# Next-batch x split shared between GpSimd and VectorE, with the x and wq prefetch DMAs rescheduled

A Trainium2 kernel in raw Bass, reviewed for correctness before it was run.

## The reference

~~~python
import numpy as np
import jax
import jax.numpy as jnp
def _softmax(x, axis=-1):
    return jax.nn.softmax(x, axis=axis)
def _gelu(x):
    return jax.nn.gelu(x, approximate=True)
def _silu(x):
    return jax.nn.silu(x)
def _sigmoid(x):
    return jax.nn.sigmoid(x)
def _layernorm(x, axis=-1, eps=1e-5):
    m = jnp.mean(x, axis=axis, keepdims=True)
    v = jnp.var(x, axis=axis, keepdims=True)
    return (x - m) / jnp.sqrt(v + eps)
def _scatter_add(tgt, idx, src, axis=0):
    return tgt.at[idx].add(src)
def _segment_sum(src, seg, n):
    return jax.ops.segment_sum(src, seg, n)
kernel_name = 'mk_conv_seq_d1_conv_nchw512_dae8b6'
def setup_inputs(seed: int = 0):
    np.random.seed(seed)
    _w = jnp.asarray
    def _rec_inputs():
        import jax
        import jax.numpy as jnp
        _gk = jax.random.key(seed)
        x = 7.22e-05 + 1 * jax.random.normal(jax.random.fold_in(_gk, 1), (16, 512, 32, 32), jnp.float32)
        return x
    x = _rec_inputs()
    def _L0_conv_setup():
        import jax, jax.numpy as jnp
        import numpy as np
        N_HEADS = 8
        key = jax.random.key(seed)
        k1, k2, k3 = jax.random.split(key, 3)
        B, C, H, W = (16, 512, 32, 32)
        x = jax.random.normal(k1, (B, C, H, W), dtype=jnp.float32)
        w_qkv = jax.random.normal(k2, (C, 3 * C), dtype=jnp.float32) * C ** (-0.5)
        b_qkv = jnp.zeros((3 * C,), dtype=jnp.float32)
        w_proj = jax.random.normal(k3, (C, C), dtype=jnp.float32) * C ** (-0.5)
        b_proj = jnp.zeros((C,), dtype=jnp.float32)
        return {'x': x, 'w_qkv': w_qkv, 'b_qkv': b_qkv, 'w_proj': w_proj, 'b_proj': b_proj}
    _L0_conv_all = _L0_conv_setup()
    _L0_conv_in = {k: v for k, v in _L0_conv_all.items() if k in ('w_qkv', 'b_qkv', 'w_proj', 'b_proj', )}
    del _L0_conv_all
    return {
        "x": x,
        "L0_conv_w_qkv": _L0_conv_in["w_qkv"],
        "L0_conv_b_qkv": _L0_conv_in["b_qkv"],
        "L0_conv_w_proj": _L0_conv_in["w_proj"],
        "L0_conv_b_proj": _L0_conv_in["b_proj"],
    }
def reference(x, L0_conv_w_qkv, L0_conv_b_qkv, L0_conv_w_proj, L0_conv_b_proj):
    import jax
    import jax.numpy as jnp
    def _L0_conv_ref(x, w_qkv, b_qkv, w_proj, b_proj):
        import jax, jax.numpy as jnp
        import numpy as np
        N_HEADS = 8
        B, C, H, W = x.shape
        S = H * W
        d_k = C // N_HEADS
        scale = d_k ** (-0.5)
        xr = x.reshape(B, C, S).transpose(0, 2, 1)
        qkv = (xr @ w_qkv + b_qkv).reshape(B, S, N_HEADS, 3 * d_k)
        q, k, v = jnp.split(qkv, 3, axis=-1)
        attn = jnp.einsum('bihd,bjhd->bijh', q, k) * scale
        attn = jax.nn.softmax(attn, axis=2)
        out = jnp.einsum('bijh,bjhd->bihd', attn, v).reshape(B, S, N_HEADS * d_k)
        out = out @ w_proj + b_proj
        out = out.transpose(0, 2, 1).reshape(B, C, H, W)
        return out + x
    def _gn(v, G=32, eps=1e-5):
        B_, C_, H_, W_ = v.shape
        g = v.reshape(B_, G, C_ // G, H_, W_)
        m = jnp.mean(g, axis=(2, 3, 4), keepdims=True)
        s = jnp.var(g, axis=(2, 3, 4), keepdims=True)
        return ((g - m) / jnp.sqrt(s + eps)).reshape(v.shape)
    def _ln_c(v, eps=1e-6):
        m = jnp.mean(v, axis=1, keepdims=True)
        s = jnp.var(v, axis=1, keepdims=True)
        return (v - m) / jnp.sqrt(s + eps)
    def _ln_t(v, eps=1e-5):
        m = jnp.mean(v, axis=-1, keepdims=True)
        s = jnp.var(v, axis=-1, keepdims=True)
        return (v - m) / jnp.sqrt(s + eps)
    def _to_tokens(v):
        B_, C_, H_, W_ = v.shape
        return v.reshape(B_, C_, H_ * W_).transpose(0, 2, 1)
    def _from_tokens(t, like):
        B_, C_, H_, W_ = like.shape
        return t.transpose(0, 2, 1).reshape(B_, C_, H_, W_)
    x = _L0_conv_ref(x, L0_conv_w_qkv, L0_conv_b_qkv, L0_conv_w_proj, L0_conv_b_proj)
    return x
_drawn_inputs = setup_inputs
def setup_inputs(seed=0):
    import zlib
    import numpy as np
    out = dict(_drawn_inputs(seed))
    spreads = {'L0_conv_b_qkv': (0.0, 0.1), 'L0_conv_b_proj': (0.0, 0.1)}
    factors = {}
    for name, (base, spread) in spreads.items():
        noise = np.random.default_rng([zlib.crc32(name.encode()), seed]).standard_normal(out[name].shape)
        drawn = base * np.exp(spread * noise) if base else spread * noise
        out[name] = jnp.asarray(drawn.astype(out[name].dtype))
    for name, factor in factors.items():
        out[name] = (out[name] * factor).astype(out[name].dtype)
    return out
~~~

## The kernel before

This version passed the check below.

~~~python
import concourse.bass as bass
from concourse import mybir
from contextlib import ExitStack
def attention_kernel(nc, x, w_qkv, b_qkv, w_proj, b_proj, out):
    f32, f32r = mybir.dt.float32, mybir.dt.float32r
    ACT = mybir.ActivationFunctionType
    ALU = mybir.AluOpType
    AXX = mybir.AxisListType.X
    P = 128
    BATCH, C, S = x.shape
    HEADS = 8
    D = C // HEADS
    SCALE = float(D) ** -0.5
    KT = C // P
    NH = 2
    HALF = S // NH
    IT = S // P
    UNITS = HEADS * IT
    HALVES = HEADS * NH
    RING = 3
    CHUNKS = KT * NH
    MOVES = 5
    TERMS = [(k, i, j) for k in range(KT) for i, j in ((0, 0), (0, 1), (1, 0))]
    NT = len(TERMS)
    GROUP = {0: ("v", 3), 6: ("out", -8), 8: ("out", -7), 14: ("out", -6), 16: ("out", -5),
             22: ("v", 4), 24: ("v", 5), 30: ("v", 6), 32: ("v", 7),
             38: ("out", -4), 40: ("out", -3), 46: ("out", -2), 48: ("out", -1),
             54: ("v", 8), 56: ("v", 9), 62: ("v", 10)}
    for head in range(HEADS):
        for n in range(NH):
            GROUP[8 * head + 2 + 2 * n] = ("qk", 2 * (head + 2) + n)
    PER_BATCH = {"qk": 16, "v": 8, "out": 8}
    QK0, V0, MAX0 = 4, 3, 6
    V_HEADS = [0, 1, 2, 3, 6, 7, 4, 5]
    V_SLOT = [2, 3, 4, 5, 2, 3, 0, 1]
    V_FROM = (2, 0)
    X_SPLIT = {44 + c: c for c in range(CHUNKS)}
    X_LOAD = {40: (0, 1, 2)} | {42 + c: (c,) for c in range(RING, CHUNKS)}
    X_SLOT = [sum(c % RING == i for c in range(CHUNKS)) for i in range(RING)]
    OS_SPLIT = {1: (0, 0), 2: (0, 1), 3: (0, 2), 4: (0, 3), 18: (1, 0), 19: (1, 1), 20: (1, 2), 21: (1, 3)}
    RES_LOAD = {3: (0, 1), 11: (2,), 12: (3,), 35: (4,), 36: (5,), 43: (6,), 44: (7,)}
    OUT_STORE = {8: 0, 10: 1, 16: 2, 18: 3, 40: 4, 42: 5, 48: 6, 50: 7}
    W_PARTS = 5
    def x_chunk(b, c):
        k, n = c % KT, c // KT
        return x[b, k * P:(k + 1) * P, n * HALF:(n + 1) * HALF]
    def tile_of(t, b, g):
        n, m = g // KT, g % KT
        return t[b, m * P:(m + 1) * P, n * HALF:(n + 1) * HALF]
    def cols(n):
        return slice(n * HALF, (n + 1) * HALF)
    class Body:
        def __init__(self, b, first=False, final=False, drain=False):
            self.b, self.first, self.drain = b, first, drain
            self.before, self.now, self.ahead = not first, not drain, not final and not drain
        def on(self, i, per):
            return self.before if i < 0 else self.now if i < per else self.ahead
        def at(self, per, i):
            if isinstance(self.b, int):
                return per * self.b + i if per * self.b + i > 0 else None
            assert per + i > 0
            return per * self.b + i
        def slot(self, unit, e):
            sums = (unit + 2) // 4
            return 2 * unit + e + (max(1, sums) if self.first and unit >= 0 else sums)
        def sum_slot(self, half):
            return 0 if self.drain else self.slot(4 * half + 5, 1) + 1
        def group(self, unit):
            for e in range(2):
                kind, i = GROUP.get(unit - e, (None, 0))
                if kind and self.on(i, PER_BATCH[kind]):
                    return kind, i, e
            return None, 0, 0
    SLOTS = 2 * UNITS + HALVES
    def bodies(engine, body):
        body(Body(0, first=True))
        with engine.Fori(1, BATCH - 1) as b:
            body(Body(b))
        body(Body(BATCH - 1, final=True))
        body(Body(BATCH, drain=True))
    ctx = ExitStack()
    with ctx:
        def sb(name, shape, dt=f32):
            return ctx.enter_context(nc.sbuf_tensor(name, shape, dt))
        def sem(name):
            return ctx.enter_context(nc.semaphore(name))
        def dram(name, shape):
            return nc.dram_tensor(name, shape, f32, kind="Internal").ap()
        wq_d = dram("wq_d", [HEADS, P, 2, KT, P])
        wv_d = dram("wv_d", [2, P, 2, KT, 4 * D])
        max_d = dram("max_d", [NH, HALF])
        sum_d = dram("sum_d", [NH, HALF])
        rinv_d = dram("rinv_d", [NH, HALF])
        wq = [sb(f"wq{i}", [P, 2, KT, P], f32r) for i in range(2)]
        wv = sb("wv", [P, 2, KT, 4 * D], f32r)
        wp = [sb(f"wp_{s}", [P, KT, C], f32r) for s in "hl"]
        xs = [sb(f"x_{s}", [P, KT, S], f32r) for s in "hl"]
        v_hl = sb("v_hl", [P, IT, 6, P], f32r)
        k1 = [sb(f"k1_{i}", [P, S], f32r) for i in range(2)]
        k2 = [sb(f"k2_{i}", [P, S], f32r) for i in range(2)]
        q1 = [sb(f"q1_{i}", [P, S], f32r) for i in range(2)]
        q2 = sb("q2", [P, S], f32r)
        qk_h = sb("qk_h", [P, S], f32r)
        qk_l = sb("qk_l", [P, S], f32r)
        p = sb("p", [P, 4, HALF])
        p_hl = sb("p_hl", [P, 2, 4, HALF], f32r)
        p_h, p_l = p_hl[:, 0], p_hl[:, 1]
        o = sb("o", [P, KT, S])
        os_hl = sb("os_hl", [P, 2, KT, HALF], f32r)
        os_h, os_l = os_hl[:, 0], os_hl[:, 1]
        ring = [sb(f"ring{i}", [P, HALF]) for i in range(RING)]
        stage = [sb(f"stage{i}", [P, HALF]) for i in range(2)]
        tmp = sb("tmp", [P, NH, HALF])
        rinv = sb("rinv", [P, NH, HALF])
        acc_h = sb("acc_h", [P, HALF], f32r)
        acc_l = sb("acc_l", [P, HALF], f32r)
        ones = sb("ones", [P, P], f32r)
        sum_row = sb("sum_row", [P, HALF])
        s64 = [sb(f"s64_{i}", [D, 8]) for i in range(NH)]
        r64 = [sb(f"r64_{i}", [D, 8]) for i in range(NH)]
        nm = sb("nm", [P, IT], f32r)
        bqk = sb("bqk", [P, HEADS])
        bv = sb("bv", [P, KT])
        bp = sb("bp", [P, KT])
        W = 3 * C
        o_flat = o[:].rearrange("p a b -> p (a b)")
        os_flat = os_hl[:].rearrange("p i a b -> p (i a b)")
        p_hl_flat = p_hl[:].rearrange("p i a b -> p (i a b)")
        w_stage = [o_flat[:, k % 2 * W:(k % 2 + 1) * W].rearrange("p (h c) -> p h c", h=HEADS) for k in range(KT)]
        w_split = [(os_flat, p_hl_flat)[k % 2] for k in range(KT)]
        wp_stage = o_flat[:, 0:KT * C].rearrange("p (k n) -> p k n", k=KT)
        x_stage = [p[:, c, :] for c in range(4)] + [t[:] for t in ring] + [o_flat[:, 2 * W:2 * W + HALF]]
        X_FIRST = [k + n * KT for k in range(KT) for n in range(NH)]
        st = [ctx.enter_context(nc.psum_tensor(f"st{i}", [P, HALF], f32)) for i in range(RING)]
        s1 = ctx.enter_context(nc.psum_tensor("s1", [P, S], f32))
        ps_o = ctx.enter_context(nc.psum_tensor("ps_o", [P, HALF], f32))
        acc = ctx.enter_context(nc.psum_tensor("acc", [P, HALF], f32))
        ps_g = ctx.enter_context(nc.psum_tensor("ps_g", [P, HALF], f32))
        qk_banks = [ps_o, acc, st[0], st[1]]
        v_banks = [ps_g, st[2], ps_o]
        const_loaded = sem("const_loaded")
        x_staged = [sem(f"x_staged{c}") for c in range(CHUNKS)]
        w_loaded = [sem(f"w_loaded{k}") for k in range(KT)]
        wp_loaded = sem("wp_loaded")
        w_high = sem("w_high")
        w_low = sem("w_low")
        w_stored = [sem(f"w_stored{i}") for i in range(2)]
        ready = sem("ready")
        bias_done = sem("bias_done")
        wq_loaded = [sem(f"wq_loaded{i}") for i in range(2)]
        wv_loaded = sem("wv_loaded")
        x_loaded = [sem(f"x_loaded{i}") for i in range(RING)]
        x_high = sem("x_high")
        x_low = sem("x_low")
        qk_done = sem("qk_done")
        h_done = sem("h_done")
        l_done = sem("l_done")
        moved = [sem(f"moved{i}") for i in range(2)]
        q2_filled = [sem(f"q2_filled{i}") for i in range(NH)]
        s1_done = sem("s1_done")
        max_done = sem("max_done")
        max_stored = [sem(f"max_stored{i}") for i in range(NH)]
        max_loaded = [sem(f"max_loaded{i}") for i in range(NH)]
        st_done = sem("st_done")
        st_free = sem("st_free")
        pl_done = sem("pl_done")
        acc_done = sem("acc_done")
        acch_done = sem("acch_done")
        accl_done = sem("accl_done")
        row_stored = [sem(f"row_stored{i}") for i in range(NH)]
        s64_loaded = [sem(f"s64_loaded{i}") for i in range(NH)]
        recip_done = sem("recip_done")
        recip_stored = [sem(f"recip_stored{i}") for i in range(NH)]
        rinv_loaded = [sem(f"rinv_loaded{i}") for i in range(4)]
        pv_done = sem("pv_done")
        half_moved = sem("half_moved")
        half_done = sem("half_done")
        norm_done = sem("norm_done")
        v_done = sem("v_done")
        vh_done = sem("vh_done")
        vl_done = sem("vl_done")
        osh_done = sem("osh_done")
        osl_done = sem("osl_done")
        prod_done = sem("prod_done")
        out_ready = sem("out_ready")
        res_loaded = [sem(f"res_loaded{i}") for i in range(2)]
        stored = [sem(f"stored{i}") for i in range(2)]
        def w_parts(k):
            qk = [w_split[k][:, s * HEADS * P:(s + 1) * HEADS * P].rearrange("p (h c) -> p h c", h=HEADS)
                  for s in range(2)]
            v = [w_split[k][:, 2 * HEADS * P + s * C:2 * HEADS * P + (s + 1) * C].rearrange("p (h d) -> p h d", h=HEADS)
                 for s in range(2)]
            return [([t[:, :, 0:D] for t in qk], w_stage[k][:, :, 0:D], SCALE),
                    ([t[:, :, D:P] for t in qk], w_stage[k][:, :, D:P], 1.0)] + [
                    ([t[:, to:to + count, :] for t in v],
                     w_stage[k][:, V_HEADS[to]:V_HEADS[to] + count, P:P + D], 1.0)
                    for to, count in ((0, 4), (4, 2), (6, 2))]
        def v_place(i):
            half, pair = i // 4 % 2, i % 4
            return v_hl[:, 2 * pair:2 * pair + 2, V_FROM[half]:V_FROM[half] + 4, :]
        def half_rows(half):
            at = half // 2 % 2 * D
            return slice(at, at + D), slice(D - at, P - at)
        block = ctx.enter_context(nc.Block())
        @block.sync
        def _(sp):
            def move_head(head):
                i = head % 2
                for dst, src in ((k1[i][0:D, :], qk_h[D:P, :]), (q1[i][0:D, :], qk_h[0:D, :]),
                                 (k1[i][D:P, :], qk_h[D:P, :]), (q1[i][D:P, :], qk_l[0:D, :]),
                                 (k2[i][D:P, :], qk_l[D:P, :])):
                    sp.dma_start(dst.bitcast(f32), src.bitcast(f32)).then_inc(moved[i], 16)
            def fill_q2(head, n):
                sp.dma_start(q2[D:P, cols(n)].bitcast(f32), q1[head % 2][0:D, cols(n)].bitcast(f32)
                             ).then_inc(q2_filled[n], 16)
            def store_max(n):
                sp.dma_start(max_d[n].rearrange("(p t) -> p t", p=P), nm[:, 4 * n:4 * n + 4].bitcast(f32)
                             ).then_inc(max_stored[n], 16)
            def load_max(n):
                sp.dma_start(q2[0:1, cols(n)].bitcast(f32), max_d[n:n + 1, :]).then_inc(max_loaded[n], 16)
            def load_wq(head):
                sp.dma_start(wq[head % 2][:].bitcast(f32), wq_d[head % HEADS]).then_inc(wq_loaded[head % 2], 16)
            def load_wv(half):
                sp.dma_start(wv[:].bitcast(f32), wv_d[half]).then_inc(wv_loaded, 16)
            def store_w(k):
                for s in range(2):
                    qk = w_split[k][:, s * HEADS * P:(s + 1) * HEADS * P].rearrange("p (h c) -> p h c", h=HEADS)
                    v = w_split[k][:, 2 * HEADS * P + s * C:2 * HEADS * P + (s + 1) * C]
                    sp.dma_start(wq_d[:, :, s, k, :].rearrange("h p c -> p h c"), qk.bitcast(f32)
                                 ).then_inc(w_stored[k % 2], 16)
                    sp.dma_start(wv_d[:, :, s, k, :].rearrange("a p c -> p a c"),
                                 v.rearrange("p (a c) -> p a c", a=2).bitcast(f32)).then_inc(w_stored[k % 2], 16)
            for i in range(2):
                sp.sem_inc(stored[i], 16)
            sp.sem_inc(st_done, 1)
            sp.sem_inc(st_free, 1)
            for k in range(KT):
                if k >= 2:
                    sp.wait_ge(w_low, W_PARTS * (k - 1))
                sp.dma_start(w_stage[k], w_qkv[k * P:(k + 1) * P, :].rearrange("p (h c) -> p h c", h=HEADS)
                             ).then_inc(w_loaded[k], 16)
                for c in (k, k + KT):
                    sp.dma_start(x_stage[c], x_chunk(0, c)).then_inc(x_staged[c], 16)
                if k >= 2:
                    store_w(k - 2)
            bq = b_qkv.rearrange("(h c) -> c h", c=3 * D)
            sp.dma_start(bqk[:], bq[0:P, :], allow_slow_non_contiguous=True).then_inc(const_loaded, 16)
            bvv = b_qkv.rearrange("(k a c) -> a c k", a=2, c=3 * D)
            for a in range(2):
                sp.dma_start(bv[a * D:(a + 1) * D, :], bvv[a, 2 * D:3 * D, :],
                             allow_slow_non_contiguous=True).then_inc(const_loaded, 16)
            sp.dma_start(bp[:], b_proj.rearrange("(m c) -> c m", c=P),
                         allow_slow_non_contiguous=True).then_inc(const_loaded, 16)
            for k in (2, 3):
                sp.wait_ge(w_low, W_PARTS * (k + 1))
                store_w(k)
            sp.dma_start(wp_stage, w_proj.rearrange("(k p) n -> p k n", p=P)).then_inc(wp_loaded, 16)
            for i in range(2):
                sp.wait_ge(w_stored[i], 16 * 4 * 2)
            load_wq(0)
            load_wq(1)
            load_wv(0)
            sp.wait_ge(l_done, 2)
            move_head(0)
            sp.wait_ge(qk_done, 2)
            load_wq(2)
            sp.wait_ge(moved[0], 16 * MOVES)
            fill_q2(0, 0)
            sp.wait_ge(max_done, 4)
            store_max(0)
            sp.wait_ge(max_stored[0], 16)
            load_max(0)
            def body(B):
                b, at = B.b, B.at
                for U in range(UNITS):
                    h, u = divmod(U, IT)
                    if u == 0 and B.now:
                        if (v := at(SLOTS, B.slot(U - 1, 1) + 1)) is not None:
                            sp.wait_ge(st_done, v)
                        else:
                            sp.wait_ge(l_done, QK0)
                        if B.on(h + 1, HEADS):
                            move_head(h + 1)
                        fill_q2(h, 1)
                    if u == 0 and B.on(h + 3, HEADS):
                        sp.wait_ge(qk_done, at(2 * HEADS, 2 * (h + 1) + 2))
                        load_wq(h + 3)
                    if u == 2 and B.now:
                        sp.wait_ge(max_done, at(UNITS, 8 * h + 8))
                        store_max(1)
                    if u == 3 and B.now:
                        sp.wait_ge(max_stored[1], at(16 * HEADS, 16 * (h + 1)))
                        load_max(1)
                    if u == 4 and B.on(h + 1, HEADS):
                        sp.wait_ge(st_done, at(SLOTS, B.slot(U - 1, 1) + 1))
                        fill_q2(h + 1, 0)
                    if u == 6 and B.on(h + 1, HEADS):
                        sp.wait_ge(max_done, at(UNITS, 8 * (h + 1) + 4))
                        store_max(0)
                    if u == 7 and B.on(h + 1, HEADS):
                        sp.wait_ge(max_stored[0], at(16 * HEADS, 16 * (h + 2)))
                        load_max(0)
                    if U % 4 == 2 and B.on(half := (U - 6) // 4, HALVES):
                        n = half % 2
                        sp.wait_ge(st_free, at(SLOTS, B.sum_slot(half) + 1))
                        sp.dma_start(sum_d[n:n + 1, :], sum_row[32 * n:32 * n + 1, :]).then_inc(row_stored[n], 16)
                    if U % 4 == 3 and B.on(half := (U - 7) // 4, HALVES):
                        n = half % 2
                        sp.wait_ge(row_stored[n], at(16 * HEADS, 16 * (half // 2 + 1)))
                        sp.dma_start(s64[n][:], sum_d[n].rearrange("(p c) -> p c", p=D)).then_inc(s64_loaded[n], 16)
                    if U % 4 == 1 and B.on(half := (U - 9) // 4, HALVES):
                        n = half % 2
                        sp.wait_ge(recip_done, at(HALVES, half + 1))
                        sp.dma_start(rinv_d[n].rearrange("(p c) -> p c", p=D), r64[n][:]).then_inc(recip_stored[n], 16)
                    if U % 4 == 2 and B.on(half := (U - 10) // 4, HALVES):
                        n = half % 2
                        rows, _ = half_rows(half)
                        sp.wait_ge(recip_stored[n], at(16 * HEADS, 16 * (half // 2 + 1)))
                        sp.dma_start(rinv[rows, n, :], rinv_d[n:n + 1, :].broadcast_to([D, HALF])
                                     ).then_inc(rinv_loaded[half % 4], 16)
                    if U == 4 and B.now:
                        sp.wait_ge(v_done, at(8, 4))
                        load_wv(1)
                    if U == 36 and B.ahead:
                        sp.wait_ge(v_done, at(8, 8))
                        load_wv(0)
                    for c in X_LOAD.get(U, ()) if B.ahead else ():
                        sp.wait_ge(x_low, at(CHUNKS, CHUNKS + max(0, c - RING + 1)))
                        sp.dma_start(ring[c % RING][:], x_chunk(b + 1, c)).then_inc(x_loaded[c % RING], 16)
                    for g in RES_LOAD.get(U, ()) if B.before else ():
                        sp.wait_ge(stored[g % 2], at(16 * KT, 16 * (g // 2) + 16 - 16 * KT))
                        sp.dma_start(stage[g % 2][:], tile_of(x, b - 1, g)).then_inc(res_loaded[g % 2], 16)
                    if U in OUT_STORE and B.before:
                        g = OUT_STORE[U]
                        sp.wait_ge(out_ready, at(8, g + 1 - 8))
                        sp.dma_start(tile_of(out, b - 1, g), stage[g % 2][:]).then_inc(stored[g % 2], 16)
            bodies(sp, body)
            for i in range(2):
                sp.wait_ge(stored[i], 16 * KT * BATCH + 16)
        @block.tensor
        def _(pe):
            def product(bank, left, right, terms):
                for e in terms:
                    k, i, j = TERMS[e]
                    mm = nc.tensor.matmul(bank[:], left(i, k), right(j, k), start=e == 0, stop=e == NT - 1)
                return mm
            def project_qk(bank, head, n, terms):
                return product(bank, lambda i, k: wq[head % 2][:, i, k, :],
                               lambda j, k: xs[j][:, k, cols(n)], terms)
            def project_out(bank, g, terms):
                m = g % KT
                return product(bank, lambda i, k: wp[i][:, k, m * P:(m + 1) * P],
                               lambda j, k: os_hl[:, j, k, :], terms)
            def project_v(bank, pair, tile):
                for e in range(NT):
                    k, i, j = TERMS[e]
                    at = (2 * pair + tile) * P
                    mm = nc.tensor.matmul(bank[:, tile * 4 * D:(tile + 1) * 4 * D], xs[j][:, k, at:at + P],
                                          wv[:, i, k, :], start=e == 0, stop=e == NT - 1)
                return mm
            def first_scores(head, it):
                for n in range(NH):
                    mm = nc.tensor.matmul(s1[:, cols(n)], q1[head % 2][:, it // 4 * HALF + it % 4:(it // 4 + 1) * HALF:4],
                                          k1[head % 2][:, cols(n)], start=True, stop=True)
                return mm
            pe.wait_ge(x_low, CHUNKS)
            for i in range(QK0):
                if i % 2 == 0:
                    pe.wait_ge(wq_loaded[i // 2], 16)
                project_qk(qk_banks[i], i // 2, i % 2, range(NT)).then_inc(qk_done, 1)
            pe.wait_ge(wp_loaded, 16)
            pe.wait_ge(const_loaded, 16 * 4)
            for m in range(KT):
                for k in range(KT):
                    mm = nc.tensor.matmul(s1[:, m:m + 1], wp_stage[:, k, m * P:(m + 1) * P], bv[:, k:k + 1],
                                          start=k == 0, stop=k == KT - 1)
            mm.then_inc(s1_done, 1)
            pe.wait_ge(wv_loaded, 16)
            for i in range(V0):
                if i == 2:
                    pe.wait_ge(l_done, 1)
                project_v(v_banks[i], i, 0)
                project_v(v_banks[i], i, 1).then_inc(v_done, 1)
            pe.wait_ge(moved[0], 16 * MOVES)
            pe.wait_ge(bias_done, 2)
            for it in range(MAX0):
                if it:
                    pe.wait_ge(max_done, it)
                first_scores(0, it).then_inc(s1_done, 1)
            pe.wait_ge(l_done, QK0)
            pe.wait_ge(vl_done, V0)
            pe.wait_ge(ready, 1)
            def body(B):
                b, at = B.b, B.at
                held = None if B.first else ("out", -9) if B.drain else ("v", 2)
                for U in range(UNITS):
                    h, u = divmod(U, IT)
                    n, i = u // 4, h % 2
                    if B.now:
                        if u % 4 == 0:
                            pe.wait_ge(q2_filled[n], at(16 * HEADS, 16 * (h + 1)))
                            pe.wait_ge(max_loaded[n], at(16 * HEADS, 16 * (h + 1)))
                        if u == IT - 1 and B.on(h + 2, HEADS):
                            pe.wait_ge(l_done, at(2 * HEADS, 2 * (h + 2) + 2))
                        for e in range(2):
                            slot, keys = B.slot(U, e), slice((2 * (u % 4) + e) * P, (2 * (u % 4) + e + 1) * P)
                            if (v := at(SLOTS, slot - 2)) is not None:
                                pe.wait_ge(st_free, v)
                            nc.tensor.matmul(st[slot % RING][:], k1[i][:, keys], q1[i][:, cols(n)],
                                             start=True, stop=False)
                            nc.tensor.matmul(st[slot % RING][:], k2[i][:, keys], q2[:, cols(n)],
                                             start=False, stop=True).then_inc(st_done, 1)
                    if B.on(event := U + MAX0, UNITS):
                        head, it = divmod(event, IT)
                        if it == 0:
                            pe.wait_ge(moved[head % 2], at(16 * MOVES * HEADS // 2, 16 * MOVES * (head // 2 + 1)))
                        pe.wait_ge(max_done, at(UNITS, event))
                        first_scores(head, it).then_inc(s1_done, 1)
                    kind, i, e = B.group(U)
                    if kind and e == 0 and held:
                        if held[0] == "qk":
                            pe.wait_ge(l_done, at(16, held[1] + 1))
                        elif held[0] == "v":
                            pe.wait_ge(vl_done, at(8, held[1] + 1))
                        else:
                            pe.wait_ge(out_ready, at(8, held[1] + 1))
                    part = range(e * NT // 2, (e + 1) * NT // 2)
                    if kind == "qk":
                        head, n = divmod(i, 2)
                        if e == 0:
                            pe.wait_ge(wq_loaded[head % 2], at(16 * HEADS // 2, 16 * (head // 2 + 1)))
                            if head == HEADS:
                                pe.wait_ge(x_low, at(CHUNKS, CHUNKS + KT * (n + 1)))
                        mm = project_qk(ps_g, head, n, part)
                        if e == 1:
                            mm.then_inc(qk_done, 1)
                    elif kind == "v":
                        if e == 0 and i % 4 == 0:
                            pe.wait_ge(wv_loaded, at(16 * 2, 16 * (i // 4 + 1)))
                        mm = project_v(ps_g, i % 4, e)
                        if e == 1:
                            mm.then_inc(v_done, 1)
                    elif kind == "out":
                        if e == 0 and i % 4 == 0:
                            pe.wait_ge(osl_done, at(8, i + 4))
                        mm = project_out(ps_g, i + 8, part)
                        if e == 1:
                            mm.then_inc(prod_done, 1)
                    if kind:
                        held = (kind, i)
                    if U % 4 == 1 and B.on(half := (U - 5) // 4, HALVES):
                        slot = B.sum_slot(half)
                        pe.wait_ge(st_free, at(SLOTS, slot - 2))
                        pe.wait_ge(accl_done, at(HALVES, half + 1))
                        nc.tensor.matmul(st[slot % RING][:], ones[:], acc_h[:], start=True, stop=False)
                        nc.tensor.matmul(st[slot % RING][:], ones[:], acc_l[:], start=False, stop=True
                                         ).then_inc(st_done, 1)
                    if B.on(unit := U - 1, UNITS):
                        head, pair = unit // IT % HEADS, unit % 4
                        if head % 4 == 0 and unit % IT < 4:
                            pe.wait_ge(vl_done, at(8, head + pair + 1))
                        if pair == 0 and (v := at(HALVES, unit // 4)) is not None:
                            pe.wait_ge(half_done, v)
                        for e in range(2):
                            slot = unit % 2 * 2 + e
                            values = v_hl[:, 2 * pair + e, V_SLOT[head], :]
                            pe.wait_ge(pl_done, at(2 * UNITS, 2 * unit + e + 1))
                            nc.tensor.matmul(ps_o[:], values, p_h[:, slot, :],
                                             start=pair == 0 and e == 0, stop=False)
                            mm = nc.tensor.matmul(ps_o[:], values, p_l[:, slot, :],
                                                  start=False, stop=pair == 3 and e == 1)
                        mm.then_inc(pv_done, 1)
            bodies(pe, body)
        @block.scalar
        def _(act):
            def qk_high(head, n, bank):
                nc.scalar.activation(qk_h[:, cols(n)], bank[:], ACT.Identity,
                                     bias=bqk[:, head % HEADS:head % HEADS + 1], scale=1.0).then_inc(h_done, 1)
            def v_high(i, bank):
                nc.scalar.activation(v_place(i)[:, :, :, 0:D], bank[:].rearrange("p (j a d) -> p j a d", j=2, a=4),
                                     ACT.Copy).then_inc(vh_done, 1)
            def split_x(c, src):
                nc.scalar.activation(xs[0][:, c % KT, cols(c // KT)], src, ACT.Copy).then_inc(x_high, 1)
            for k in range(KT):
                act.wait_ge(w_loaded[k], 16)
                if k >= 2:
                    act.wait_ge(w_stored[k % 2], 16 * 4)
                for dst, src, scale in w_parts(k):
                    nc.scalar.activation(dst[0], src, ACT.Copy, scale=scale).then_inc(w_high, 1)
                for c in (k, k + KT):
                    act.wait_ge(x_staged[c], 16)
                    split_x(c, x_stage[c])
            act.wait_ge(wp_loaded, 16)
            for i in range(2):
                nc.scalar.activation(wp[0][:, 2 * i:2 * i + 2, :], wp_stage[:, 2 * i:2 * i + 2, :],
                                     ACT.Copy).then_inc(w_high, 1)
            act.wait_ge(bias_done, 1)
            for i in range(QK0):
                if i == 2:
                    for j in range(V0):
                        act.wait_ge(v_done, j + 1)
                        v_high(j, v_banks[j])
                    act.wait_ge(moved[0], 16 * MOVES)
                act.wait_ge(qk_done, i + 1)
                qk_high(i // 2, i % 2, qk_banks[i])
            def body(B):
                b, at = B.b, B.at
                for U in range(UNITS):
                    h, u = divmod(U, IT)
                    if U % 4 == 1 and B.on(half := (U - 5) // 4, HALVES):
                        rows, other = half_rows(half)
                        act.wait_ge(pv_done, at(UNITS, 4 * half + 4))
                        if (v := at(8, 2 * (half // 4) + half % 2 - 1)) is not None:
                            act.wait_ge(norm_done, v)
                        nc.scalar.copy(tmp[rows, half % 2, :], ps_o[other, :]).then_inc(half_moved, 1)
                    if B.now:
                        for e in range(2):
                            slot, to = B.slot(U, e), U % 2 * 2 + e
                            act.wait_ge(st_done, at(SLOTS, slot + 1))
                            if (v := at(2 * UNITS, 2 * (U - 2) + e + 1)) is not None:
                                act.wait_ge(acc_done, v)
                                act.wait_ge(pl_done, v)
                            nc.scalar.activation(p[:, to, :], st[slot % RING][:], ACT.Exp)
                            if e == 0 and (v := at(UNITS, U - 1)) is not None:
                                act.wait_ge(pv_done, v)
                            nc.scalar.activation(p_h[:, to, :], st[slot % RING][:], ACT.Exp).then_inc(st_free, 1)
                    kind, i, e = B.group(U)
                    if kind == "qk" and e == 1:
                        head, n = divmod(i, 2)
                        act.wait_ge(qk_done, at(16, i + 1))
                        if n == 0:
                            act.wait_ge(moved[(head - 1) % 2],
                                        at(16 * MOVES * HEADS // 2, 16 * MOVES * ((head - 1) // 2 + 1)))
                        qk_high(head, n, ps_g)
                    if kind == "v" and e == 1:
                        act.wait_ge(v_done, at(8, i + 1))
                        if (v := at(UNITS, (-16, 16, 48)[i // 4])) is not None:
                            act.wait_ge(pv_done, v)
                        v_high(i, ps_g)
                    if U % 4 == 0 and B.on(half := (U - 4) // 4, HALVES):
                        act.wait_ge(acc_done, at(2 * UNITS, 8 * half + 8))
                        nc.scalar.copy(acc_h[:], acc[:]).then_inc(acch_done, 1)
                    if U % 4 == 1 and B.on(half := (U - 5) // 4, HALVES):
                        slot, n = B.sum_slot(half), half % 2
                        if (v := at(16 * HEADS, 16 * (half // 2))) is not None:
                            act.wait_ge(row_stored[n], v)
                        act.wait_ge(st_done, at(SLOTS, slot + 1))
                        nc.scalar.copy(sum_row[32 * n:32 * n + 1, :], st[slot % RING][32 * n:32 * n + 1, :]
                                       ).then_inc(st_free, 1)
                    if U in X_SPLIT and B.ahead:
                        c = X_SPLIT[U]
                        i = c % RING
                        act.wait_ge(x_loaded[i], at(16 * X_SLOT[i], 16 * (c // RING + 1)))
                        act.wait_ge(qk_done, at(16, 15 + c // KT))
                        split_x(c, ring[i][:])
                    if U in OS_SPLIT and B.before:
                        n, k = OS_SPLIT[U]
                        act.wait_ge(norm_done, at(8, 2 * k + n + 1 - 8))
                        if (n, k) == (1, 0):
                            act.wait_ge(prod_done, at(8, KT - 8))
                        nc.scalar.copy(os_h[:, k, :], o[:, k, cols(n)]).then_inc(osh_done, 1)
            bodies(act, body)
        @block.vector
        def _(dve):
            def qk_low(head, n, bank):
                nc.vector.scalar_tensor_tensor(out=qk_l[:, cols(n)], in0=bank[:],
                                               scalar=bqk[:, head % HEADS:head % HEADS + 1],
                                               in1=qk_h[:, cols(n)].bitcast(f32),
                                               op0=ALU.add, op1=ALU.subtract).then_inc(l_done, 1)
            def v_low(i, bank):
                v = v_place(i)
                nc.vector.tensor_tensor(v[:, :, :, D:P], bank[:].rearrange("p (j a d) -> p j a d", j=2, a=4),
                                        v[:, :, :, 0:D].bitcast(f32), ALU.subtract).then_inc(vl_done, 1)
            def add_probs(B, unit, e):
                probs = p[:, unit % 2 * 2 + e, :]
                dve.wait_ge(st_free, B.at(SLOTS, B.slot(unit, e) + 1))
                if unit % 4 == 0 and e == 0:
                    if (v := B.at(HALVES, unit // 4)) is not None:
                        dve.wait_ge(accl_done, v)
                    nc.vector.tensor_copy(acc[:], probs).then_inc(acc_done, 1)
                else:
                    dve.wait_ge(acc_done, B.at(2 * UNITS, 2 * unit + e))
                    nc.vector.tensor_tensor(acc[:], acc[:], probs, ALU.add).then_inc(acc_done, 1)
            def maximum(it):
                nc.vector.tensor_reduce(nm[:, it:it + 1], s1[:], AXX, ALU.max, negate=True).then_inc(max_done, 1)
            nc.vector.memset(ones[:].bitcast(f32), 1.0)
            nc.vector.memset(q2[0:D, :].bitcast(f32), 0.0)
            for i in range(2):
                nc.vector.memset(k2[i][0:D, :].bitcast(f32), 0.0)
            for k in range(KT):
                for part, (dst, src, scale) in enumerate(w_parts(k)):
                    dve.wait_ge(w_high, W_PARTS * k + part + 1)
                    nc.vector.scalar_tensor_tensor(out=dst[1], in0=src, scalar=scale, in1=dst[0].bitcast(f32),
                                                   op0=ALU.mult, op1=ALU.subtract).then_inc(w_low, 1)
            for i in range(2):
                nc.vector.memset(k2[i][0:1, :].bitcast(f32), 1.0).then_inc(ready, 1)
            dve.wait_ge(const_loaded, 16 * 4)
            nc.vector.tensor_scalar(bqk[0:D, :], bqk[0:D, :], SCALE, None, ALU.mult).then_inc(bias_done, 1)
            for i in range(2):
                dve.wait_ge(w_high, W_PARTS * KT + i + 1)
                nc.vector.tensor_tensor(wp[1][:, 2 * i:2 * i + 2, :], wp_stage[:, 2 * i:2 * i + 2, :],
                                        wp[0][:, 2 * i:2 * i + 2, :].bitcast(f32), ALU.subtract).then_inc(w_low, 1)
            dve.wait_ge(bias_done, 1)
            dve.wait_ge(s1_done, 1)
            nc.vector.tensor_tensor(bp[:], s1[:, 0:KT], bp[:], ALU.add).then_inc(bias_done, 1)
            for i in range(QK0):
                if i == 2:
                    for j in range(V0):
                        dve.wait_ge(vh_done, j + 1)
                        v_low(j, v_banks[j])
                dve.wait_ge(h_done, i + 1)
                qk_low(i // 2, i % 2, qk_banks[i])
            for it in range(MAX0):
                dve.wait_ge(s1_done, it + 2)
                maximum(it)
            def body(B):
                b, at = B.b, B.at
                for U in range(UNITS):
                    h, u = divmod(U, IT)
                    if U % 4 == 1 and B.on(half := (U - 5) // 4, HALVES):
                        rows, _ = half_rows(half)
                        dve.wait_ge(acch_done, at(HALVES, half + 1))
                        nc.vector.tensor_tensor(acc_l[:], acc[:], acc_h[:].bitcast(f32), ALU.subtract
                                                ).then_inc(accl_done, 1)
                        dve.wait_ge(half_moved, at(HALVES, half + 1))
                        nc.vector.tensor_tensor(tmp[rows, half % 2, :], ps_o[rows, :], tmp[rows, half % 2, :],
                                                ALU.add).then_inc(half_done, 1)
                    if B.on(unit := U - 1, UNITS):
                        add_probs(B, unit, 0)
                    if B.on(event := U + MAX0, UNITS):
                        head, it = divmod(event, IT)
                        if it % 4 == 0 and (v := at(16 * HEADS, 16 * head)) is not None:
                            dve.wait_ge(max_stored[it // 4], v)
                        dve.wait_ge(s1_done, at(UNITS, event + 2))
                        maximum(it)
                    if B.on(unit := U - 1, UNITS):
                        add_probs(B, unit, 1)
                    if U % 4 == 0 and B.on(half := (U - 8) // 4, HALVES):
                        n = half % 2
                        dve.wait_ge(s64_loaded[n], at(16 * HEADS, 16 * (half // 2 + 1)))
                        nc.vector.reciprocal(r64[n][:], s64[n][:]).then_inc(recip_done, 1)
                    kind, i, e = B.group(U)
                    if kind == "qk" and e == 1:
                        dve.wait_ge(h_done, at(16, i + 1))
                        qk_low(i // 2, i % 2, ps_g)
                    if kind == "v" and e == 1:
                        dve.wait_ge(vh_done, at(8, i + 1))
                        v_low(i, ps_g)
                    if kind == "out" and e == 1:
                        g = i + 8
                        dve.wait_ge(prod_done, at(8, i + 1))
                        dve.wait_ge(res_loaded[g % 2], at(16 * KT, 16 * (g // 2 + 1) - 16 * KT))
                        nc.vector.scalar_tensor_tensor(out=stage[g % 2][:], in0=ps_g[:],
                                                       scalar=bp[:, g % KT:g % KT + 1], in1=stage[g % 2][:],
                                                       op0=ALU.add, op1=ALU.add).then_inc(out_ready, 1)
            bodies(dve, body)
        @block.gpsimd
        def _(pool):
            def split_x(c, src):
                k, n = c % KT, c // KT
                nc.gpsimd.tensor_tensor(xs[1][:, k, cols(n)], src, xs[0][:, k, cols(n)].bitcast(f32),
                                        ALU.subtract).then_inc(x_low, 1)
            for i, c in enumerate(X_FIRST):
                pool.wait_ge(x_high, i + 1)
                split_x(c, x_stage[c])
            def body(B):
                b, at = B.b, B.at
                for U in range(UNITS):
                    if B.now:
                        for e in range(2):
                            to = U % 2 * 2 + e
                            pool.wait_ge(st_free, at(SLOTS, B.slot(U, e) + 1))
                            if e == 0 and (v := at(UNITS, U - 1)) is not None:
                                pool.wait_ge(pv_done, v)
                            nc.gpsimd.tensor_tensor(p_l[:, to, :], p[:, to, :], p_h[:, to, :].bitcast(f32),
                                                    ALU.subtract).then_inc(pl_done, 1)
                    if U % 16 in (3, 7) and B.on(pair := (U - 19) // 16, KT):
                        n = U % 16 // 4
                        pool.wait_ge(half_done, at(HALVES, 4 * pair + 2 + n + 1))
                        for odd in range(2):
                            pool.wait_ge(rinv_loaded[2 * odd + n], at(16 * KT, 16 * (pair + 1)))
                        nc.gpsimd.tensor_tensor(o[:, pair % KT, cols(n)], tmp[:, n, :], rinv[:, n, :],
                                                ALU.mult).then_inc(norm_done, 1)
                    if U in X_SPLIT and B.ahead:
                        c = X_SPLIT[U]
                        pool.wait_ge(x_high, at(CHUNKS, CHUNKS + c + 1))
                        split_x(c, ring[c % RING][:])
                    if U in OS_SPLIT and B.before:
                        n, k = OS_SPLIT[U]
                        pool.wait_ge(osh_done, at(8, 4 * n + k + 1 - 8))
                        nc.gpsimd.tensor_tensor(os_l[:, k, :], o[:, k, cols(n)], os_h[:, k, :].bitcast(f32),
                                                ALU.subtract).then_inc(osl_done, 1)
            bodies(pool, body)
def kernel(x, L0_conv_w_qkv, L0_conv_b_qkv, L0_conv_w_proj, L0_conv_b_proj):
    import numpy as np
    import concourse.bacc as bacc
    from concourse.bass_utils import run_bass_kernel_spmd
    x = np.asarray(x)
    batch, channels, height, width = x.shape
    arrays = {
        "x_in": np.ascontiguousarray(x).reshape(batch, channels, height * width),
        "w_qkv_in": np.ascontiguousarray(L0_conv_w_qkv),
        "b_qkv_in": np.ascontiguousarray(L0_conv_b_qkv),
        "w_proj_in": np.ascontiguousarray(L0_conv_w_proj),
        "b_proj_in": np.ascontiguousarray(L0_conv_b_proj),
    }
    nc = bacc.Bacc("TRN2", target_bir_lowering=False, num_devices=1)
    ins = [nc.dram_tensor(n, a.shape, mybir.dt.from_np(a.dtype), kind="ExternalInput").ap()
           for n, a in arrays.items()]
    out = nc.dram_tensor("out", arrays["x_in"].shape, mybir.dt.float32, kind="ExternalOutput").ap()
    attention_kernel(nc, *ins, out)
    result = run_bass_kernel_spmd(nc, [arrays], core_ids=[0])
    return result.results[0]["out"].reshape(x.shape)
~~~

## The change

The low-part subtraction that splits the next batch's x into two float32r terms is divided: GpSimd keeps the channel blocks with k below 2, and VectorE takes the other two. The single `x_low` count becomes two counts, one per channel-block pair, so that each consumer can wait on the right producer. The first three ring loads are spread over units 41 to 43, and the `load_wq` prefetch moves from u 0 to u 3, so that the urgent `move_head`, `fill_q2` and max DMAs of each head go out first.

~~~diff
--- before.py
+++ after.py
@@ -34,9 +34,10 @@
     V_HEADS = [0, 1, 2, 3, 6, 7, 4, 5]
     V_SLOT = [2, 3, 4, 5, 2, 3, 0, 1]
     V_FROM = (2, 0)
     X_SPLIT = {44 + c: c for c in range(CHUNKS)}
-    X_LOAD = {40: (0, 1, 2)} | {42 + c: (c,) for c in range(RING, CHUNKS)}
+    X_LOAD = {41: (0,), 42: (1,), 43: (2,)} | {42 + c: (c,) for c in range(RING, CHUNKS)}
+    X_POOL = [c for c in range(CHUNKS) if c % KT < 2]
     X_SLOT = [sum(c % RING == i for c in range(CHUNKS)) for i in range(RING)]
     OS_SPLIT = {1: (0, 0), 2: (0, 1), 3: (0, 2), 4: (0, 3), 18: (1, 0), 19: (1, 1), 20: (1, 2), 21: (1, 3)}
     RES_LOAD = {3: (0, 1), 11: (2,), 12: (3,), 35: (4,), 36: (5,), 43: (6,), 44: (7,)}
     OUT_STORE = {8: 0, 10: 1, 16: 2, 18: 3, 40: 4, 42: 5, 48: 6, 50: 7}
@@ -150,9 +151,9 @@
         wq_loaded = [sem(f"wq_loaded{i}") for i in range(2)]
         wv_loaded = sem("wv_loaded")
         x_loaded = [sem(f"x_loaded{i}") for i in range(RING)]
         x_high = sem("x_high")
-        x_low = sem("x_low")
+        x_low = [sem(f"x_low{i}") for i in range(2)]
         qk_done = sem("qk_done")
         h_done = sem("h_done")
         l_done = sem("l_done")
         moved = [sem(f"moved{i}") for i in range(2)]
@@ -281,17 +282,17 @@
                             sp.wait_ge(l_done, QK0)
                         if B.on(h + 1, HEADS):
                             move_head(h + 1)
                         fill_q2(h, 1)
-                    if u == 0 and B.on(h + 3, HEADS):
-                        sp.wait_ge(qk_done, at(2 * HEADS, 2 * (h + 1) + 2))
-                        load_wq(h + 3)
                     if u == 2 and B.now:
                         sp.wait_ge(max_done, at(UNITS, 8 * h + 8))
                         store_max(1)
                     if u == 3 and B.now:
                         sp.wait_ge(max_stored[1], at(16 * HEADS, 16 * (h + 1)))
                         load_max(1)
+                    if u == 3 and B.on(h + 3, HEADS):
+                        sp.wait_ge(qk_done, at(2 * HEADS, 2 * (h + 1) + 2))
+                        load_wq(h + 3)
                     if u == 4 and B.on(h + 1, HEADS):
                         sp.wait_ge(st_done, at(SLOTS, B.slot(U - 1, 1) + 1))
                         fill_q2(h + 1, 0)
                     if u == 6 and B.on(h + 1, HEADS):
@@ -324,9 +325,13 @@
                     if U == 36 and B.ahead:
                         sp.wait_ge(v_done, at(8, 8))
                         load_wv(0)
                     for c in X_LOAD.get(U, ()) if B.ahead else ():
-                        sp.wait_ge(x_low, at(CHUNKS, CHUNKS + max(0, c - RING + 1)))
+                        if c >= RING:
+                            i = (c - RING) % KT // 2
+                            sp.wait_ge(x_low[i], at(KT, KT + (c - RING) // KT * 2 + (c - RING) % 2 + 1))
+                        elif c == 0:
+                            sp.wait_ge(x_low[1], at(KT, KT))
                         sp.dma_start(ring[c % RING][:], x_chunk(b + 1, c)).then_inc(x_loaded[c % RING], 16)
                     for g in RES_LOAD.get(U, ()) if B.before else ():
                         sp.wait_ge(stored[g % 2], at(16 * KT, 16 * (g // 2) + 16 - 16 * KT))
                         sp.dma_start(stage[g % 2][:], tile_of(x, b - 1, g)).then_inc(res_loaded[g % 2], 16)
@@ -362,9 +367,10 @@
                 for n in range(NH):
                     mm = nc.tensor.matmul(s1[:, cols(n)], q1[head % 2][:, it // 4 * HALF + it % 4:(it // 4 + 1) * HALF:4],
                                           k1[head % 2][:, cols(n)], start=True, stop=True)
                 return mm
-            pe.wait_ge(x_low, CHUNKS)
+            for i in range(2):
+                pe.wait_ge(x_low[i], KT)
             for i in range(QK0):
                 if i % 2 == 0:
                     pe.wait_ge(wq_loaded[i // 2], 16)
                 project_qk(qk_banks[i], i // 2, i % 2, range(NT)).then_inc(qk_done, 1)
@@ -429,9 +435,10 @@
                         head, n = divmod(i, 2)
                         if e == 0:
                             pe.wait_ge(wq_loaded[head % 2], at(16 * HEADS // 2, 16 * (head // 2 + 1)))
                             if head == HEADS:
-                                pe.wait_ge(x_low, at(CHUNKS, CHUNKS + KT * (n + 1)))
+                                for j in range(2):
+                                    pe.wait_ge(x_low[j], at(KT, KT + 2 * (n + 1)))
                         mm = project_qk(ps_g, head, n, part)
                         if e == 1:
                             mm.then_inc(qk_done, 1)
                     elif kind == "v":
@@ -638,8 +645,14 @@
                     if U % 4 == 0 and B.on(half := (U - 8) // 4, HALVES):
                         n = half % 2
                         dve.wait_ge(s64_loaded[n], at(16 * HEADS, 16 * (half // 2 + 1)))
                         nc.vector.reciprocal(r64[n][:], s64[n][:]).then_inc(recip_done, 1)
+                    if U in X_SPLIT and B.ahead and X_SPLIT[U] not in X_POOL:
+                        c = X_SPLIT[U]
+                        k, n = c % KT, c // KT
+                        dve.wait_ge(x_high, at(CHUNKS, CHUNKS + c + 1))
+                        nc.vector.tensor_tensor(xs[1][:, k, cols(n)], ring[c % RING][:], xs[0][:, k, cols(n)].bitcast(f32),
+                                                ALU.subtract).then_inc(x_low[1], 1)
                     kind, i, e = B.group(U)
                     if kind == "qk" and e == 1:
                         dve.wait_ge(h_done, at(16, i + 1))
                         qk_low(i // 2, i % 2, ps_g)
@@ -658,9 +671,9 @@
         def _(pool):
             def split_x(c, src):
                 k, n = c % KT, c // KT
                 nc.gpsimd.tensor_tensor(xs[1][:, k, cols(n)], src, xs[0][:, k, cols(n)].bitcast(f32),
-                                        ALU.subtract).then_inc(x_low, 1)
+                                        ALU.subtract).then_inc(x_low[k // 2], 1)
             for i, c in enumerate(X_FIRST):
                 pool.wait_ge(x_high, i + 1)
                 split_x(c, x_stage[c])
             def body(B):
@@ -680,9 +693,9 @@
                         for odd in range(2):
                             pool.wait_ge(rinv_loaded[2 * odd + n], at(16 * KT, 16 * (pair + 1)))
                         nc.gpsimd.tensor_tensor(o[:, pair % KT, cols(n)], tmp[:, n, :], rinv[:, n, :],
                                                 ALU.mult).then_inc(norm_done, 1)
-                    if U in X_SPLIT and B.ahead:
+                    if U in X_SPLIT and B.ahead and X_SPLIT[U] in X_POOL:
                         c = X_SPLIT[U]
                         pool.wait_ge(x_high, at(CHUNKS, CHUNKS + c + 1))
                         split_x(c, ring[c % RING][:])
                     if U in OS_SPLIT and B.before:
~~~

## The check

The check is the build for the chip, then a run in the instruction-level simulator with its race detector on. The run must end, and the outputs must be finite and agree with the reference within bounds. The ways it can end:

A. it passes
B. a data race: two accesses to the same memory (SBUF, PSUM or DRAM) that nothing orders, a PSUM bank conflict among them
C. a semaphore race: a wait that different increments can meet, or an increment or clear that is not ordered with a wait and can change what the wait sees
D. deadlock or hang: instructions wait on each other for ever, whether the build finds the cycle, the simulator stops, or the run times out
E. NaN or inf turns up in an output or on the way
F. wrong values: finite, but they differ from the reference by more than the check allows
G. a read of memory that was never written or still holds another tile's data, or an access out of bounds
H. the build refuses the kernel: no space, an operand or instruction that the hardware rules do not allow, or a check of the builder such as low-precision accumulation
I. the chip stops the program with an error

## The review, before the run

**Counts of `x_low`.** In the preamble GpSimd splits all eight chunks with `.then_inc(x_low[k // 2], 1)`. That gives four increments on each semaphore and matches `pe.wait_ge(x_low[i], KT)`. In each body with `B.ahead`, `X_POOL` is [0, 1, 4, 5], so GpSimd adds four to `x_low[0]`. VectorE adds four to `x_low[1]` for chunks 2, 3, 6, 7, at units 46, 47, 50, 51. PE waits for 4b+6 on both before i=16 and 4b+8 before i=17. These are exactly chunks 0–3 and then all eight.

**Two incrementers of `x_low[1]`.** GpSimd adds the first four and VectorE the rest. VectorE's first increment follows `x_high`, which ACT raises only after `act.wait_ge(qk_done, ...)`. PE raises `qk_done` only after waiting for 4 on both semaphores. The increments are therefore ordered.

**Ring reuse inside a batch.** For c ≥ 3 the wait names chunk c−3:
- c=3 waits for `x_low[0]` at 4b+5.
- c=4 waits for `x_low[0]` at 4b+6.
- c=5 waits for `x_low[1]` at 4b+5.
- c=6 waits for `x_low[1]` at 4b+6.
- c=7 waits for `x_low[0]` at 4b+7.

Each matches the position of the old chunk in its own producer's order. ACT's read of the ring is covered because both producers wait on `x_high`.

**Ring reuse across batches.** This place deserves the least trust. Only c=0 waits, and only on `x_low[1]`. Ring 2 was last read for chunk 5, which GpSimd counts on `x_low[0]`; c=2 has no direct wait for it. The order is transitive. PE waited for both counts at 4b+4 at unit 52 of the previous batch. Every later `st_done` follows that wait, and SP waits on `st_done` at unit 40 before issuing c=0..2. For batch 0, SP's preamble wait on `qk_done` follows PE's wait for all eight chunks. The unchanged code already relies on such chains: `store_max` overwrites `max_d` with no direct wait on the earlier load.

**`xs[1]`.** VectorE's write follows `x_high`, hence the same `qk_done` gate (15 for the first half, 16 for the second) that protected GpSimd's write. The last v product of the current batch, v 7 at units 32–33, is earlier in PE order. GpSimd and VectorE write different k blocks.

**Deadlock.** VectorE now stalls on ACT at the same unit.
- At unit 46 it needs ACT's chunk 2, which SP loaded at 43.
- At unit 47 it needs chunk 3, loaded at SP unit 45 after GpSimd's chunk 0.
- At unit 50 it needs chunk 6, loaded at SP unit 48 after VectorE's unit 47.
- At unit 51 it needs chunk 7, loaded at SP unit 49 after GpSimd's chunk 4. ACT first runs `qk_high` for i=16, needing PE's unit 51. PE needs chunks 0–3 and `max_done` 64b+57; VectorE supplies the latter at unit 50, before its split there.

VectorE's `add_probs` and `maximum` precede the new wait in each unit. ACT's same-unit wait on VectorE's `acc_done` occurs only where U % 4 is 0, and VectorE has no split there. VectorE's `qk_low` for i=16 follows its split, while ACT's `qk_high` precedes ACT's split, so no cycle closes. SP's max, `fill_q2` and `move_head` transfers precede the blocking x load in their unit.

**`load_wq` at u 3.** It keeps its wait on `qk_done` at 2(h+1)+2, satisfied in the previous head. PE first needs head h+3 at unit 8(h+1)+2, protected by `wq_loaded`. The count per buffer is unchanged, and no earlier PE wait depends on the move.

**Operands and numerics.** VectorE runs the same fp32 subtract into float32r that it already runs for `wp[1]`; all operands are in SBUF at partition 0. There is no PSUM change and no new buffer.

**Scope.** The local `i`, `j`, `k` and `n` in the bodies are not reused wrongly. All four old uses of `x_low` are rewritten. First, final and drain bodies gate correctly on `B.ahead`.

Chances: A 93%, B 2.5%, C 1.5%, D 1.5%, E 0.2%, F 0.6%, G 0.2%, H 0.4%, I 0.1%.

Forecast: A

## The result

The version passed the check. It also gave the right result on a Trainium2 chip.

## Why

**Two producers, two counts.** Before the change GpSimd alone raised `x_low`, so one count named one chunk. Now GpSimd splits chunks 0, 1, 4, 5 and VectorE splits 2, 3, 6, 7, and nothing orders, for one, VectorE's chunk 2 after GpSimd's chunk 1.

The code gives each its own semaphore in the bodies. GpSimd uses `.then_inc(x_low[k // 2], 1)`, and k is 0 or 1 there, while VectorE uses `.then_inc(x_low[1], 1)`. The ring waits select by the old chunk: `i = (c - RING) % KT // 2`. For c = 3 to 7 this gives `x_low[0]` at 4b+5 and 4b+6, `x_low[1]` at 4b+5 and 4b+6, then `x_low[0]` at 4b+7. These are chunks 0, 1, 2, 3 and 4, each counted in its own producer's order.

A single shared count would have been unsafe (not run). VectorE's chunk 2 can finish while GpSimd is still on chunk 1. The count of two would then be met by chunks 0 and 2. The load of c = 4 would overwrite `ring[1]` while GpSimd was reading chunk 1 from it.

**The shared start of `x_low[1]`.** GpSimd raises it four times in the preamble and VectorE raises it afterwards. VectorE's first increment needs `x_high`. ACT raises that after `act.wait_ge(qk_done, at(16, 15 + c // KT))`, and PE produced that `qk_done` after waiting for `KT` on both semaphores. So no VectorE increment can stand in for one of the first four.

**Reuse of the ring in the next batch.** Only c = 0 waits directly, with `sp.wait_ge(x_low[1], at(KT, KT))`. That covers chunks 6 and 7, in rings 0 and 1. Ring 2 last held chunk 5, which counts on `x_low[0]`.

Its order is indirect. At unit 52 PE waits on both semaphores through `pe.wait_ge(x_low[j], at(KT, KT + 2 * (n + 1)))`. Later `st_done` increments follow that wait, and SP waits on `st_done` at unit 40 of the next batch. The simulator's race detector accepted the result.

**`xs[1]`.** VectorE writes it only after `x_high`, so the same `qk_done` gate that protected GpSimd's write protects this one. Chunks 0–3 follow qk 14, the last current-batch qk reader of the first half. Chunks 4–7 follow qk 15.

**Progress.** VectorE's split waits on ACT in the same unit. ACT waits in each such unit on `acc_done` for probabilities two units back, which VectorE adds one unit back, before that unit's split. Where U % 4 is 0, ACT also waits for an addition that VectorE makes in the same unit, but VectorE has no split in such a unit. At unit 51 ACT runs `qk_high` for i = 16 before its split, and PE needs only chunks 0–3 for it.

An off-by-one in SP's count could have closed a cycle (not run). With one more at c = 6, SP would stop at unit 48, before that `dma_start`, waiting for chunk 6 itself. VectorE splits chunk 6 at unit 50, after ACT reads the data this DMA was to bring.

**`load_wq`.** The move to `u == 3` keeps its `qk_done` wait and its counts. PE first needs that head's weights at unit 8(h+1)+2.

**Not settled.** Pass results do not show which of the overlapping direct and indirect orders are needed. They also give no timing.

## On a chip

The chip run gave the right result, but neither how often it was run nor its speed is shown. The Trainium skill, "SBUF — State Buffer", says that a VectorE instruction with two SBUF inputs and a GpSimd instruction that reads SBUF lock each other out of a shared port; both halves of the divided split are of that kind, so the gain from sharing the work is left open by a simulator pass.

## The review in hindsight

The forecast was right. The deciding step was to match each ring wait to its producer's own order ("Each matches the position of the old chunk in its own producer's order"), together with closing an indirect case: "Ring 2 was last read for chunk 5, which GpSimd counts on `x_low[0]`; c=2 has no direct wait for it." The review did not stop at the missing wait. It followed the chain through PE's unit 52 and SP's `st_done` wait.

One small gap is in the deadlock part: "ACT's same-unit wait on VectorE's `acc_done` occurs only where U % 4 is 0". That is true as worded, but ACT also waits on `acc_done` in each unit with a split, for `2 * (U - 2) + e + 1`. The review did not work that wait out. It is safe because VectorE makes that addition one unit earlier, ahead of its split, which the order of `add_probs` and the new block shows.

## What to carry to other kernels

When work that one engine did is divided between two, check that every count waited on names increments of one engine, that the two engines' increments are ordered by a chain that can be quoted, or that the wait needs all of them. Recompute each buffer-reuse wait by all of the buffer's readers, since the last of them may now sit on another engine and another semaphore. Where a direct wait is missing, follow the chain through the other engines before calling it a race, and then place the new blocking wait in each engine's code order to look for a cycle.
